# A change to a kernel

A Trainium2 kernel in Tile for eight cores. Each change is traced through the code before it is run; then its result is given, and at the end why.

## The inputs

From the reference program:

~~~python
kernel_name = 'mk_prb_d1_jaxref_r4_f01439'
_drawn_inputs = setup_float32
def setup_float32(seed: int=0):
    np.random.seed(seed)
    _w = jnp.asarray
    def _L0_attn_setup():
        import jax, jax.numpy as jnp
        import numpy as np
        D_MODEL = 256
        NUM_HEADS = 16
        D_K = D_MODEL // NUM_HEADS
        ROPE_THETA = 10000.0
        def _apply_rope(t):
            S, dk = (t.shape[-2], t.shape[-1])
            inv_freq = 1.0 / ROPE_THETA ** (jnp.arange(0, dk, 2) / dk)
            angles = jnp.outer(jnp.arange(S), inv_freq)
            cos = jnp.repeat(jnp.cos(angles), 2, axis=-1).astype(t.dtype)
            sin = jnp.repeat(jnp.sin(angles), 2, axis=-1).astype(t.dtype)
            t_even = t[..., 0::2]
            t_odd = t[..., 1::2]
            t_rot = jnp.stack([-t_odd, t_even], axis=-1).reshape(t.shape)
            return t * cos + t_rot * sin
        key = jax.random.key(0)
        kx, kq, kk, kv, ko = jax.random.split(key, 5)
        B, S = (4, 512)
        std = (2.0 / (D_MODEL + D_MODEL)) ** 0.5
        def w(k):
            return jax.random.truncated_normal(k, -3.0, 3.0, (D_MODEL, D_MODEL), jnp.float32) * std
        return {'x': jax.random.normal(kx, (B, S, D_MODEL), jnp.float32), 'Wq': w(kq), 'Wk': w(kk), 'Wv': w(kv), 'Wo': w(ko)}
    _L0_attn_in = _L0_attn_setup()
    def _L0_ffn_setup():
        import jax, jax.numpy as jnp
        import numpy as np
        B, S, H, E = (2, 512, 256, 16)
        key = jax.random.key(0)
        k0, k1, k2, k3 = jax.random.split(key, 4)
        tokens = jax.random.normal(k0, (B, S, H), dtype=jnp.float32)
        gate_w = jax.random.normal(k1, (E, H), dtype=jnp.float32) * H ** (-0.5)
        expert_w = jax.random.normal(k2, (E, H, H), dtype=jnp.float32) * H ** (-0.5)
        expert_b = jax.random.normal(k3, (E, H), dtype=jnp.float32) * 0.01
        return {'tokens': tokens, 'gate_w': gate_w, 'expert_w': expert_w, 'expert_b': expert_b}
    _L0_ffn_in = _L0_ffn_setup()
    _d = {'L0_attn_x': _L0_attn_in['x'], 'L0_attn_Wq': _L0_attn_in['Wq'], 'L0_attn_Wk': _L0_attn_in['Wk'], 'L0_attn_Wv': _L0_attn_in['Wv'], 'L0_attn_Wo': _L0_attn_in['Wo'], 'L0_ffn_gate_w': _L0_ffn_in['gate_w'], 'L0_ffn_expert_w': _L0_ffn_in['expert_w'], 'L0_ffn_expert_b': _L0_ffn_in['expert_b']}
    _x0 = _d['L0_attn_x']
    _d['L0_attn_x'] = jax.random.normal(jax.random.fold_in(jax.random.key(0), 1), (8, 1024, 256), dtype=_x0.dtype)
    del _x0
    return _d
def setup_float32(seed=0):
    import zlib
    import numpy as np
    out = dict(_drawn_inputs(seed))
    spreads = {}
    factors = {'L0_ffn_expert_b': 26.919}
    for name, (base, spread) in spreads.items():
        noise = np.random.default_rng([zlib.crc32(name.encode()), seed]).standard_normal(out[name].shape)
        drawn = base * np.exp(spread * noise) if base else spread * noise
        out[name] = jnp.asarray(drawn.astype(out[name].dtype))
    for name, factor in factors.items():
        out[name] = (out[name] * factor).astype(out[name].dtype)
    return out
def setup_inputs():
    return {k: jnp.asarray(v).astype(jnp.bfloat16) for k, v in setup_float32(0).items()}
~~~

## The kernel

This version passes the check below.

~~~python
import numpy as np
import concourse.bass as bass
from concourse import mybir
from contextlib import ExitStack
ACT = mybir.ActivationFunctionType
ALU = mybir.AluOpType
AX = mybir.AxisListType
BF = mybir.dt.bfloat16
F16 = mybir.dt.float16
F32 = mybir.dt.float32
U16 = mybir.dt.uint16
U32 = mybir.dt.uint32
I32 = mybir.dt.int32
CORES = ("core_a", "core_b", "hbm")
CAP = 192
NSLOT = 16 * CAP
PLAN = True
SAFE = 272.0
def input_shard_spec():
    return {"L0_attn_x": (CORES, None, None)}
def _consts():
    import ml_dtypes
    bf = ml_dtypes.bfloat16
    d = np.arange(16)
    inv = 1.0 / 10000.0 ** ((2 * (d // 2)) / 16.0)
    ang = np.arange(1024)[None, :] * inv[:, None]
    cos = np.cos(ang)
    sin = np.sin(ang) * np.where(d % 2 == 0, -1.0, 1.0)[:, None]
    tab = np.stack([np.tile(cos, (8, 1)), np.tile(sin, (8, 1)),
                    np.tile(cos * 0.25, (8, 1)), np.tile(sin * 0.25, (8, 1))], axis=1)
    tab = tab.reshape(128, 4, 4, 256).transpose(0, 2, 1, 3).astype(bf)
    p = np.arange(128)[:, None]
    m = np.arange(128)[None, :]
    head = p // 16 == np.arange(8)[None, :]
    cb = np.concatenate([
        np.eye(128),
        head.astype(float),
        head * 16.0,
        (p <= m).astype(float),
        (p < m).astype(float),
        np.broadcast_to(m % 16, (128, 128)),
        np.broadcast_to(np.arange(CAP)[None, :], (128, CAP)),
        np.where(m > p, -1e30, 0.0),
    ], axis=1).astype(bf)
    cf = np.concatenate([
        (p % 16 == m % 16).astype(float),
        head * 2.0,
        2.0 * (128 * np.arange(8)[None, :] + p),
        np.broadcast_to(np.arange(16)[None, :], (128, 16)),
        (p // 16 % 2 == np.arange(2)[None, :]).astype(float),
    ], axis=1).astype(np.float32)
    return tab, cb, cf
def kernel(tc, ins, outs):
    nc = tc.nc
    x_d = ins["L0_attn_x"][0].rearrange("(t p) d -> p t d", p=128)
    out = outs[0]
    tab_np, cb_np, cf_np = _consts()
    tab_d = nc.inline_tensor(tab_np, name="rope_tab")
    cb_d = nc.inline_tensor(cb_np, name="const_bf")
    cf_d = nc.inline_tensor(cf_np, name="const_f32")
    E = mybir.EngineType
    with ExitStack() as es:
        cst = es.enter_context(tc.sbuf_pool(name="cst", bufs=1))
        wk = es.enter_context(tc.sbuf_pool(name="wk", bufs=3))
        ptp = es.enter_context(tc.sbuf_pool(name="ptp", bufs=5))
        ps_s = es.enter_context(tc.psum_pool(name="ps_s", bufs=2))
        ps_v = es.enter_context(tc.psum_pool(name="ps_v", bufs=2))
        ps_m = es.enter_context(tc.psum_pool(name="ps_m", bufs=2))
        es.enter_context(tc.manual_schedule())
        V_, A_, P_, T_ = nc.vector, nc.scalar, nc.gpsimd, nc.tensor
        def misc(shape, dt):
            return ps_m.tile(shape, dt, name="m", tag="m")
        A_.preload_act_table_set("natural_log_exp_and_others")
        x = cst.tile([128, 8, 256], BF, name="x")
        xr = cst.tile([128, 8, 256], BF, name="xr")
        W = {}
        for nm in ("k", "q", "v", "o"):
            W[nm] = cst.tile([128, 2, 256], BF, name="w" + nm)
        cb = cst.tile([128, 848], BF, name="cb")
        tab = cst.tile([128, 4, 4, 256], BF, name="tab")
        cf = cst.tile([128, 162], F32, name="cf")
        gwT = cst.tile([128, 2, 16], BF, name="gwT")
        xT = cst.tile([128, 2, 1024], BF, name="xT")
        eb = cst.tile([1, 4096], BF, name="eb")
        ewT = cst.tile([128, 2, 4096], BF, name="ewT")
        y_d = nc.dram_tensor("y_rows", (NSLOT, 256), BF)
        def wsrc(nm):
            return ins["L0_attn_W" + nm].rearrange("(c p) o -> p c o", p=128)
        ld = nc.sync.dma_start
        ld(out=x[:, 0:2, :], in_=x_d[:, 0:2, :])
        ld(out=W["k"][:], in_=wsrc("k"))
        ld(out=W["q"][:], in_=wsrc("q"))
        ld(out=cb[:, 0:272], in_=cb_d[:, 0:272])
        ld(out=tab[:, 0], in_=tab_d[:, 0])
        ld(out=cf[:], in_=cf_d[:, :])
        ld(out=x[:, 2:8, :], in_=x_d[:, 2:8, :])
        ld(out=W["v"][:], in_=wsrc("v"))
        ld(out=tab[:, 1:4], in_=tab_d[:, 1:4])
        ld(out=cb[:, 272:848], in_=cb_d[:, 272:848])
        ld(out=W["o"][:], in_=wsrc("o"))
        ld(out=xr[:], in_=x_d)
        ld(out=eb[:], in_=ins["L0_ffn_expert_b"].rearrange("e d -> (e d)").unsqueeze(0))
        nc.sync.dma_start_transpose(out=xT[:], in_=ins["L0_attn_x"][0])
        nc.sync.dma_start_transpose(out=gwT[:], in_=ins["L0_ffn_gate_w"][:, :])
        for i in range(8):
            nc.sync.dma_start_transpose(out=ewT[:, :, 512 * i:512 * i + 512], in_=ins["L0_ffn_expert_w"].rearrange("e d h -> (e d) h")[512 * i:512 * i + 512, :])
        eye, blk, blk16, dmask, tri = cb[:, 0:128], cb[:, 128:136], cb[:, 136:144], cb[:, 144:272], cb[:, 272:400]
        mod16, colno, cmask = cb[:, 400:528], cb[:, 528:720], cb[:, 720:848]
        A16, blk2, tok2, iota16, par = cf[:, 0:128], cf[:, 128:136], cf[:, 136:144], cf[:, 144:160], cf[:, 160:162]
        eps = cst.tile([128, 1], F32, name="eps")
        V_.memset(eps[:], 1e-5)
        mhalf = cst.tile([128, 8], F32, name="mhalf")
        V_.memset(mhalf[:], -0.5)
        ones = cst.tile([128, 512], BF, name="ones")
        V_.memset(ones[:], 1.0)
        ind = cst.tile([128, 6], BF, name="ind")
        V_.memset(ind[:], 0.0)
        g = cst.tile([128, 4], F32, name="g")
        Q = cst.tile([128, 2, 1024], BF, name="Q")
        K = cst.tile([128, 2, 2, 1024], BF, name="K")
        V = cst.tile([128, 8, 16, 17], BF, name="V")
        pw = ps_v.tile([128, 512], F32, name="pv", tag="pv")
        def warm(n):
            for i in range(n):
                T_.matmul(pw[:], lhsT=ones[:, 0:128], rhs=ones[:], start=True, stop=True, skip_group_check=True)
        warm(10)
        for nm in ("k", "q"):
            Wr = cst.tile([128, 2, 256], BF, name="wr" + nm)
            src = W[nm][:].rearrange("p c (i two) -> p (c i) two", two=2)
            dst = Wr[:].rearrange("p c (i two) -> p (c i) two", two=2)
            P_.tensor_copy(out=dst[:, :, 0:1], in_=src[:, :, 1:2])
            P_.tensor_copy(out=dst[:, :, 1:2], in_=src[:, :, 0:1])
            W["r" + nm] = Wr
        st = cst.tile([128, 8, 6], F32, name="st")
        mv = cst.tile([128, 8, 2], F32, name="mv")
        rstd = cst.tile([128, 8], F32, name="rstd")
        lv = cst.tile([128, 8], F32, name="lv")
        xn = cst.tile([128, 8, 256], BF, name="xn")
        xnT = cst.tile([128, 1024, 2], BF, name="xnT")
        o_sb = cst.tile([128, 8, 256], BF, name="o_sb")
        y_sb = cst.tile([128, 8, 256], BF, name="y_sb")
        xm = cst.tile([128, 8, 256], F32, name="xm")
        def stats(ts):
            for t in ts:
                V_.bn_stats(out=st[:, t, :], in_=x[:, t, :])
                V_.bn_aggr(out=mv[:, t, :], in_=st[:, t, :])
            sl = slice(ts[0], ts[-1] + 1)
            if ts[0] == 0:
                A_.activation(lv[:, sl], mv[:, sl, 1], ACT.Ln, bias=eps[:])
                A_.activation(rstd[:, sl], lv[:, sl], ACT.Exp, scale=-0.5)
                return
            P_.tensor_scalar(out=lv[:, sl], in0=mv[:, sl, 1], scalar1=1e-5, scalar2=None, op0=ALU.add)
            P_.tensor_tensor(out=rstd[:, sl], in0=lv[:, sl], in1=mhalf[:, sl], op=ALU.pow)
        def norm(ts):
            for t in ts:
                V_.tensor_scalar(out=xn[:, t, :], in0=x[:, t, :], scalar1=mv[:, t, 0:1], scalar2=rstd[:, t:t + 1], op0=ALU.subtract, op1=ALU.mult)
        def flip(qr):
            p = misc([128, 2, 256], BF)
            for v in range(2):
                for c in range(2):
                    T_.transpose(p[:, c, 128 * v:128 * v + 128], xn[:, 2 * qr + v, 128 * c:128 * c + 128], eye)
            V_.tensor_copy(out=xnT[:, 256 * qr:256 * qr + 256, :].rearrange("p n c -> p c n"), in_=p[:])
        sqs, qraw = {}, {}
        def rope(qr, ki, c):
            nm = "kq"[ki]
            cs = slice(256 * qr, 256 * qr + 256)
            p = misc([128, 2, 256], F32)
            for b, w in enumerate((W[nm], W["r" + nm])):
                for ic in range(2):
                    T_.matmul(p[:, b, :], lhsT=w[:, ic, 128 * c:128 * c + 128], rhs=xnT[:, cs, ic], start=ic == 0, stop=ic == 1, skip_group_check=True)
            t12 = wk.tile([128, 2, 256], BF, name="t12")
            V_.tensor_tensor(out=t12[:], in0=p[:], in1=tab[:, qr, 2 * ki:2 * ki + 2, :], op=ALU.mult)
            if ki == 0:
                r = wk.tile([128, 256], BF, name="r")
                rv = r[:]
            else:
                if qr not in qraw:
                    qraw[qr] = wk.tile([128, 2, 256], BF, name="qraw")
                rv = qraw[qr][:, c, :]
            V_.tensor_tensor(out=rv, in0=t12[:, 0, :], in1=t12[:, 1, :], op=ALU.add)
            if qr not in sqs:
                sqs[qr] = wk.tile([128, 2, 2, 256], BF, name="sq")
            if ki == 0:
                for s_ in range(2):
                    if qr == 0:
                        A_.mul(K[:, s_, c, cs], rv, par[:, s_:s_ + 1])
                    else:
                        V_.tensor_scalar(out=K[:, s_, c, cs], in0=rv, scalar1=par[:, s_:s_ + 1], scalar2=None, op0=ALU.mult)
            if qr == 0 and ki == 1:
                A_.activation(sqs[qr][:, ki, c, :], rv, ACT.Square)
            else:
                P_.tensor_tensor(out=sqs[qr][:, ki, c, :], in0=rv, in1=rv, op=ALU.mult)
        def values(qr):
            p = misc([128, 2, 256], F32)
            for v in range(2):
                t = 2 * qr + v
                for ic in range(2):
                    T_.matmul(p[:, v, :], lhsT=xnT[:, 128 * t:128 * t + 128, ic], rhs=W["v"][:, ic, :], start=ic == 0, stop=ic == 1, skip_group_check=True)
            src = p[:].rearrange("p v (h d) -> p v h d", d=16)
            if qr <= 1:
                A_.copy(V[:, 2 * qr:2 * qr + 2, :, 0:16], src)
            else:
                V_.tensor_copy(out=V[:, 2 * qr:2 * qr + 2, :, 0:16], in_=src)
        def guard1(qr):
            p = misc([128, 2, 2, 16], F32)
            sq = sqs[qr]
            first = True
            for ki in range(2):
                for c in range(2):
                    for v in range(2):
                        T_.matmul(p[:, ki, v, 8 * c:8 * c + 8], lhsT=sq[:, ki, c, 128 * v:128 * v + 128], rhs=(blk, blk16)[ki],
                                  start=first, stop=(ki, c, v) == (1, 1, 1), skip_group_check=True)
                        first = False
            mx = wk.tile([128, 1], F32, name="mx")
            V_.tensor_reduce(out=mx[:], in_=p[:].rearrange("p a b c -> p (a b c)"), axis=AX.X, op=ALU.max)
            V_.tensor_scalar(out=ind[:, qr + 1:qr + 2], in0=mx[:], scalar1=SAFE, scalar2=indf[:, qr:qr + 1], op0=ALU.is_gt, op1=ALU.max)
            V_.tensor_copy(out=indf[:, qr + 1:qr + 2], in_=ind[:, qr + 1:qr + 2])
        def guard2(qr):
            p = misc([128, 1], F32)
            T_.matmul(p[:], lhsT=ones[:, 0:128], rhs=ind[:, qr + 1:qr + 2], start=True, stop=True)
            V_.tensor_scalar(out=g[:, qr:qr + 1], in0=p[:], scalar1=0.5, scalar2=None, op0=ALU.is_lt)
            V_.tensor_scalar(out=Q[:, :, 256 * qr:256 * qr + 256], in0=qraw[qr][:], scalar1=g[:, qr:qr + 1], scalar2=None, op0=ALU.mult)
        indf = cst.tile([128, 5], F32, name="indf")
        V_.memset(indf[:], 0.0)
        def hsj(h):
            return h % 2, h // 8, 32 * ((h % 8) // 2)
        class Unit:
            def __init__(self, qt0, heads, last=False):
                self.qt0, self.heads = qt0, heads
                self.pv = None
                self.kbs = [qt0, qt0 + 1] + list(range(qt0))
                self.n = {}
                self.pt = {}
                self.s = {}
            def scores(self, kb, fill=0):
                qs = max(self.qt0, kb)
                n = (self.qt0 + 2 - qs) * 128
                s = ps_s.tile([128, 2, 2, 256], F32, name="s", tag="s")
                while fill > 0:
                    w = min(fill, 512)
                    T_.matmul(s[:, 0].rearrange("p a n -> p (a n)")[:, 0:w], lhsT=ones[:, 0:128], rhs=ones[:, 0:w], start=True, stop=True, skip_group_check=True)
                    fill -= w
                for i in (0, 2, 1, 3):
                    s_, c, r = hsj(self.heads[i])
                    T_.matmul(s[:, i // 2, i % 2, 0:n], lhsT=K[r:r + 32, s_, c, 128 * kb:128 * kb + 128],
                              rhs=Q[r:r + 32, c, 128 * qs:128 * qs + n], start=True, stop=True, skip_group_check=True)
                self.s[kb] = s
            def exps(self, kb):
                qs = max(self.qt0, kb)
                n = (self.qt0 + 2 - qs) * 128
                s = self.s.pop(kb)
                pt = ptp.tile([128, 2, 2, 256], BF, name="pt", tag="pt")
                A_.activation(pt[:, :, :, 0:n], s[:, :, :, 0:n], ACT.Exp)
                self.pt[kb] = pt
            def mask(self, kb):
                if kb < self.qt0:
                    return None
                pt = self.pt[kb]
                if self.qt0 < 4:
                    P_.affine_select(out=pt[:, :, :, 0:128], in_=pt[:, :, :, 0:128], pattern=[[0, 2], [0, 2], [1, 128]],
                                     base=0, channel_multiplier=-1, compare_op=ALU.is_ge, fill=0.0)
                    return "pool"
                pm = pt[:].rearrange("p a b n -> p (a b) n")[:, :, 0:128]
                V_.tensor_tensor(out=pm, in0=pm, in1=dmask.unsqueeze(1).to_broadcast([128, 4, 128]), op=ALU.mult)
                return "dve"
            def pvs(self, kb):
                qs = max(self.qt0, kb)
                if self.pv is None:
                    self.pv = ps_v.tile([128, 2, 4, 17], F32, name="pv", tag="pv")
                pt = self.pt.pop(kb)
                for qt in range(qs, self.qt0 + 2):
                    for i, h in enumerate(self.heads):
                        T_.matmul(self.pv[:, qt - self.qt0, i, :], lhsT=pt[:, i // 2, i % 2, 128 * (qt - qs):128 * (qt - qs) + 128],
                                  rhs=V[:, kb, h, :], start=kb == self.kbs[0] and qt == qs and i == 0,
                                  stop=kb == self.kbs[-1] and qt == self.qt0 + 1 and i == 3, skip_group_check=True)
                if kb == self.kbs[-1]:
                    rec = wk.tile([128, 2, 4], F32, name="rec")
                    V_.reciprocal(rec[:], self.pv[:, :, :, 16])
                    ov = o_sb[:, self.qt0:self.qt0 + 2, 16 * self.heads[0]:16 * self.heads[0] + 64].rearrange("p t (h d) -> p t h d", d=16)
                    V_.tensor_tensor(out=ov, in0=self.pv[:, :, :, 0:16], in1=rec[:].unsqueeze(3).to_broadcast([128, 2, 4, 16]), op=ALU.mult)
        oTs = {}
        def fin1(t):
            p = misc([128, 2, 128], BF)
            for c in range(2):
                T_.transpose(p[:, c, :], o_sb[:, t, 128 * c:128 * c + 128], eye)
            oTs[t] = wk.tile([128, 2, 128], BF, name="oT", tag="oT%d" % (t % 2))
            V_.tensor_copy(out=oTs[t][:], in_=p[:])
        def fin2(t, k0=0, k1=5, pool=None):
            if k0 == 0:
                pos[t] = misc([128, 256], F32)
            po = pos[t]
            for k in range(k0, k1):
                if k == 0:
                    l, r = eye, xr[:, t, :]
                elif k < 3:
                    l, r = dg[t][:, k - 1, :], yg[:, k - 1, t, :]
                else:
                    l, r = oTs[t][:, k - 3, :], W["o"][:, k - 3, :]
                T_.matmul(po[:], lhsT=l, rhs=r, start=k == 0, stop=k == 4)
            if k1 == 5:
                V_.tensor_copy(out=y_sb[:, t, :], in_=po[:])
        pos, dg = {}, {}
        yg = cst.tile([128, 2, 8, 256], BF, name="yg")
        def diag(t):
            dg[t] = wk.tile([128, 2, 128], BF, name="dg")
            for k in range(2):
                V_.tensor_scalar(out=dg[t][:, k, :], in0=eye, scalar1=R["w2"][:, k, t:t + 1], scalar2=None, op0=ALU.mult)
        R = {}
        def tl(name, shape, dt):
            R[name] = cst.tile(shape, dt, name=name)
            return R[name]
        tl("S_sb", [128, 16], F32)
        def route1():
            pS = misc([128, 16], F32)
            for c in range(2):
                T_.matmul(pS[:], lhsT=ones[:, 0:128], rhs=gwT[:, c, :], start=c == 0, stop=c == 1)
            V_.tensor_copy(out=R["S_sb"][:], in_=pS[:])
        def route2():
            pl = misc([128, 8, 16], F32)
            for t in range(8):
                for c in range(2):
                    T_.matmul(pl[:, t, :], lhsT=xT[:, c, 128 * t:128 * t + 128], rhs=gwT[:, c, :], start=c == 0 and t == 0, stop=c == 1 and t == 7, skip_group_check=True)
            nrm, lg = tl("nrm", [128, 8, 16], F32), tl("lg", [128, 8, 16], F32)
            V_.tensor_tensor(out=nrm[:], in0=mv[:, :, 0:1].to_broadcast([128, 8, 16]), in1=R["S_sb"][:].unsqueeze(1).to_broadcast([128, 8, 16]), op=ALU.mult)
            V_.tensor_tensor(out=lg[:], in0=pl[:], in1=nrm[:], op=ALU.subtract)
            V_.tensor_tensor(out=lg[:], in0=lg[:], in1=rstd[:].unsqueeze(2).to_broadcast([128, 8, 16]), op=ALU.mult)
        def route3():
            lg = R["lg"]
            m8, i8 = tl("m8", [128, 8, 8], F32), tl("i8", [128, 8, 8], U32)
            for t in range(8):
                V_.max(out=m8[:, t, :], in_=lg[:, t, :])
                V_.max_index(out=i8[:, t, :], in_max=m8[:, t, :], in_values=lg[:, t, :])
        def route4():
            ef, OH, M = tl("ef", [128, 2, 8], F32), tl("OH", [128, 2, 8, 16], BF), tl("M", [128, 8, 16], BF)
            V_.tensor_copy(out=ef[:], in_=R["i8"][:, :, 0:2].rearrange("p t k -> p k t"))
            for k in range(2):
                V_.tensor_tensor(out=OH[:, k], in0=iota16.unsqueeze(1).to_broadcast([128, 8, 16]), in1=ef[:, k, :].unsqueeze(2).to_broadcast([128, 8, 16]), op=ALU.is_equal)
            V_.tensor_tensor(out=M[:], in0=OH[:, 0], in1=OH[:, 1], op=ALU.add)
        def route5(lo, hi):
            if lo == 0:
                R["pp"] = misc([128, 8, 16], F32)
            pp, M = R["pp"], R["M"]
            for t in range(lo, hi):
                for u in range(t + 1):
                    T_.matmul(pp[:, t, :], lhsT=tri if u == t else ones[:, 0:128], rhs=M[:, u, :], start=t == 0, stop=t == 7 and u == 7, skip_group_check=True)
        def route6():
            OH, ef, pp = R["OH"], R["ef"], R["pp"]
            rk = tl("rk", [128, 2, 8, 16], F32)
            for k in range(2):
                V_.tensor_tensor(out=rk[:, k], in0=pp[:], in1=OH[:, k], op=ALU.mult)
            rank, okm = tl("rank", [128, 2, 8], F32), tl("okm", [128, 2, 8], F32)
            V_.tensor_reduce(out=rank[:], in_=rk[:], axis=AX.X, op=ALU.add)
            V_.tensor_scalar(out=okm[:], in0=rank[:], scalar1=float(CAP), scalar2=None, op0=ALU.is_lt)
            slot, sd = tl("slot", [128, 2, 8], F32), tl("sd", [128, 2, 8], F32)
            V_.scalar_tensor_tensor(out=slot[:], in0=ef[:], scalar=float(CAP), in1=rank[:], op0=ALU.mult, op1=ALU.add)
            V_.scalar_tensor_tensor(out=sd[:], in0=slot[:], scalar=-4000.0, in1=okm[:], op0=ALU.add, op1=ALU.mult)
            si, li, lf = tl("si", [128, 2, 8], I32), tl("li", [128, 2, 2, 8], I32), tl("lf", [128, 2, 16], F32)
            V_.tensor_scalar(out=si[:], in0=sd[:], scalar1=4000.0, scalar2=None, op0=ALU.add)
            V_.tensor_scalar(out=li[:, 0], in0=si[:], scalar1=15, scalar2=None, op0=ALU.bitwise_and)
            V_.tensor_scalar(out=li[:, 1], in0=si[:], scalar1=4, scalar2=None, op0=ALU.logical_shift_right)
            V_.tensor_copy(out=lf[:], in_=li[:].rearrange("p a k t -> p a (k t)"))
        def route7(lo, hi):
            if lo == 0:
                R["pid"] = misc([128, CAP], F32)
            for kt in range(lo, hi):
                L = wk.tile([128, 128], BF, name="L")
                V_.tensor_scalar(out=L[:], in0=mod16, scalar1=R["lf"][:, 0, kt:kt + 1], scalar2=None, op0=ALU.is_equal)
                Rr = wk.tile([128, CAP], F16, name="Rr")
                V_.tensor_scalar(out=Rr[:], in0=colno, scalar1=R["lf"][:, 1, kt:kt + 1], scalar2=tok2[:, kt % 8:kt % 8 + 1], op0=ALU.is_equal, op1=ALU.mult)
                T_.matmul(R["pid"][:], lhsT=L[:], rhs=Rr[:], start=kt == 0, stop=kt == 15)
            if hi == 16:
                V_.tensor_copy(out=tl("ix", [128, CAP], U16)[:], in_=R["pid"][:])
        def route8():
            sc = tl("sc", [128, 2, 8], U32)
            V_.tensor_tensor(out=sc[:], in0=R["slot"][:], in1=R["okm"][:], op=ALU.mult)
        def route10():
            lg, m8 = R["lg"], R["m8"]
            ex, Z = tl("ex", [128, 8, 16], F32), tl("Z", [128, 2, 8], F32)
            V_.tensor_tensor(out=ex[:], in0=lg[:], in1=m8[:, :, 0:1].to_broadcast([128, 8, 16]), op=ALU.subtract)
            V_.tensor_tensor(out=Z[:, 1], in0=m8[:, :, 1], in1=m8[:, :, 0], op=ALU.subtract)
        def route11():
            ex, Z = R["ex"], R["Z"]
            A_.activation(ex[:], ex[:], ACT.Exp)
            A_.activation(Z[:, 1], Z[:, 1], ACT.Exp)
        def route12():
            ex, Z = R["ex"], R["Z"]
            w2, wf = tl("w2", [128, 2, 8], F32), tl("wf", [128, 2, 8], F32)
            V_.tensor_reduce(out=Z[:, 0], in_=ex[:], axis=AX.X, op=ALU.add)
            V_.reciprocal(wf[:, 0], Z[:, 0])
            V_.tensor_tensor(out=wf[:, 1], in0=wf[:, 0], in1=Z[:, 1], op=ALU.mult)
            V_.tensor_tensor(out=w2[:], in0=wf[:], in1=R["okm"][:], op=ALU.mult)
        xg = cst.tile([128, NSLOT, 2], BF, name="xg")
        def gather(i):
            P_.indirect_copy(xg[:, 512 * i:512 * i + 512, :], xnT[:], R["ix"][:, 32 * i:32 * i + 32], i_know_this_is_slow=True)
        def expert(m):
            p = misc([128, 256], F32)
            cuts = {0: ((0, 128, 0),), 1: ((0, 64, 0), (64, 128, 1)), 2: ((0, 128, 1),)}[m % 3]
            for lo, hi, de in cuts:
                e = 2 * (m // 3) + de
                for c in range(2):
                    T_.matmul(p[lo:hi, :], lhsT=xg[:, 128 * m + lo:128 * m + hi, c], rhs=ewT[:, c, 256 * e:256 * e + 256], start=c == 0, stop=False, skip_group_check=True)
                T_.matmul(p[lo:hi, :], lhsT=ones[0:1, 0:hi - lo], rhs=eb[0:1, 256 * e:256 * e + 256], start=False, stop=True, skip_group_check=True)
            if m % 3 == 0:
                R["yb"] = wk.tile([128, 3, 256], BF, name="yb")
            V_.tensor_scalar(out=R["yb"][:, m % 3, :], in0=p[:], scalar1=0.0, scalar2=None, op0=ALU.max)
            if m % 3 == 2:
                nc.sync.dma_start(out=y_d[128 * (m - 2):128 * (m + 1), :].rearrange("(i p) d -> p i d", p=128), in_=R["yb"][:])
        def pick(t, k):
            P_.indirect_dma_start(out=yg[:, k, t, :], out_offset=None, in_=y_d[:, :], in_offset=bass.IndirectOffsetOnAxis(ap=R["sc"][:, k, t:t + 1], axis=0))
        stats([0, 1])
        norm([0, 1])
        flip(0)
        warm(3)
        for c in range(2):
            rope(0, 0, c)
            warm(2)
            rope(0, 1, c)
            warm(2)
        values(0)
        warm(3)
        stats([2, 3])
        P_.memset(V[:, :, :, 16:17], 1.0)
        guard1(0)
        warm(3)
        norm([2, 3])
        guard2(0)
        warm(1)
        flip(1)
        warm(2)
        steps = []
        for ch in range(4):
            for h0 in (0, 4, 8, 12):
                u = Unit(2 * ch, [h0, h0 + 1, h0 + 2, h0 + 3])
                steps += [(u, kb) for kb in u.kbs]
        n = len(steps)
        cur = {"pe": 0.0, "dve": 0.0, "pool": 0.0, "act": 0.0}
        jobs = []
        def job(name, f, *a, dep=(), ph=(), cols=0, by=None, bank=False):
            jobs.append(dict(name=name, f=f, a=a, dep=dep, ph=ph, cols=cols, by=by, bank=bank))
        def q_jobs(qr, by):
            for ki, c in ((0, 0), (1, 0), (0, 1), (1, 1)):
                job("rope%d%d%d" % (qr, ki, c), rope, qr, ki, c, dep=("flip%d" % qr,), ph=(("pe", .53), ("dve", .85 if ki else 1.25), ("pool", .63)), cols=1024, by=by, bank=True)
            job("v%d" % qr, values, qr, dep=("flip%d" % qr,), ph=(("pe", .53), ("dve", .6) if qr > 1 else ("act", .48)), cols=1024, by=by, bank=True)
            job("ga%d" % qr, guard1, qr, dep=tuple("rope%d%d%d" % (qr, ki, c) for ki in range(2) for c in range(2)), ph=(("pe", .1), ("dve", .4)), by=by, bank=True)
            job("gb%d" % qr, guard2, qr, dep=("ga%d" % qr,), ph=(("pe", .02), ("dve", .4)), by=by, bank=True)
        def n_jobs(qr):
            ts = [2 * qr, 2 * qr + 1]
            job("st%d" % qr, stats, ts, ph=(("dve", .85), ("pool", 1.)))
            job("no%d" % qr, norm, ts, dep=("st%d" % qr,), ph=(("dve", .55),))
            job("flip%d" % qr, flip, qr, dep=("no%d" % qr,), ph=(("pe", .27), ("dve", .6)), cols=512, bank=True)
        q_jobs(1, 7)
        n_jobs(2)
        q_jobs(2, 23)
        n_jobs(3)
        job("r1", route1, ph=(("pe", .02), ("dve", .1)), bank=True)
        job("r2", route2, dep=("r1", "st3"), ph=(("pe", .45), ("dve", .7)), cols=256, bank=True)
        job("r3", route3, dep=("r2",), ph=(("dve", 1.4),))
        job("r4", route4, dep=("r3",), ph=(("dve", .8),))
        job("r10", route10, dep=("r3",), ph=(("dve", .3),))
        job("r5", route5, 0, 8, dep=("r4",), ph=(("pe", .95),), cols=576, bank="pp")
        job("r6", route6, dep=("r5",), ph=(("dve", 1.6),), bank="-pp")
        job("r11", route11, dep=("r10",), ph=(("act", .3),))
        for i in range(4):
            job("r7%d" % i, route7, 4 * i, 4 * i + 4, dep=("r6",) if i == 0 else ("r7%d" % (i - 1),), ph=(("dve", 1.6), ("pe", .4)) + ((("dve", .3),) if i == 3 else ()), cols=768, bank="pid" if i == 0 else ("-pid" if i == 3 else False))
        job("r8", route8, dep=("r6",), ph=(("dve", .1),))
        job("r12", route12, dep=("r11", "r6"), ph=(("dve", .4),))
        for i in range(6):
            job("ga_%d" % i, gather, i, dep=("r73", "flip3"), ph=(("pool", 2.95),))
        q_jobs(3, 47)
        for m in range(24):
            job("ex%d" % m, expert, m, dep=("ga_%d" % ((128 * m + 127) // 512),) + (("ex%d" % (m - 1),) if m else ()), ph=(("pe", .4 if m % 3 != 1 else .8), ("dve", .34)), cols=512 if m % 3 != 1 else 1024, bank=True)
        for t in range(8):
            for k in range(2):
                job("pk%d%d" % (t, k), pick, t, k, dep=("ex23", "st_y"), ph=(("pool", .96),))
        for t in range(6):
            job("di%d" % t, diag, t, dep=("r12", "pk%d0" % t), ph=(("dve", .3),))
            job("f1%d" % t, fin1, t, dep=("di%d" % t,), ph=(("pe", .13), ("dve", .34)), cols=256, bank=True)
            job("f2%d" % t, fin2, t, dep=("f1%d" % t, "pk%d1" % t, "ch%d" % (t // 2)), ph=(("pe", .66), ("dve", .34)), cols=1280, bank=True)
        for t in (6, 7):
            job("di%d" % t, diag, t, dep=("r12", "pk%d0" % t), ph=(("dve", .3),))
        SEM, S_T, PV_T = .15, .27, .22
        fin_t = {"flip1": 0.0, "st_y": 0.0}
        hold, banks = {}, [0.0, 0.0]
        exp_end, s_rdy, p_rdy, log = {-1: 0.0}, {}, {}, []
        def try_job(j, limit):
            if not all(d in fin_t for d in j["dep"]):
                return False
            t = max([fin_t[d] for d in j["dep"]] + [0.0])
            b = None
            if j["bank"] and str(j["bank"])[0] != "-":
                b = min((x for x in (0, 1) if x not in hold.values()), key=lambda x: banks[x], default=None)
                if b is None:
                    return False
                t = max(t, banks[b])
            c2, tt = dict(cur), t
            for k, (e, d) in enumerate(j["ph"]):
                start = max(c2[e], tt)
                if start - c2[e] > .3 and k == 0 and start > limit - .5 * d:
                    return False
                c2[e] = start + d
                tt = c2[e] + SEM
                if e == "pe" and c2[e] > limit + .1:
                    return False
                if e == "act" and start > limit - .2:
                    return False
                if e == "dve" and start > limit + .3:
                    return False
                if e == "pool" and start > limit + 1.0:
                    return False
            cur.update(c2)
            if isinstance(j["bank"], str):
                if j["bank"][0] == "-":
                    banks[hold.pop(j["bank"][1:])] = tt
                else:
                    hold[j["bank"]] = b
            elif b is not None:
                banks[b] = tt
            fin_t[j["name"]] = tt
            if j["name"] == "ex23":
                fin_t["st_y"] = tt + 2.5
            return True
        def run_jobs(limit, until=None):
            out = []
            while True:
                for j in jobs:
                    if try_job(j, limit):
                        jobs.remove(j)
                        out.append(j)
                        j["f"](*j["a"])
                        break
                else:
                    if until is None or until in fin_t:
                        return out
                    limit += .3
                if until is not None and until in fin_t:
                    return out
        need = {0: None, 8: "gb1", 24: "gb2", 48: "gb3"}
        def emit_scores(i):
            u, kb = steps[i]
            if need.get(i):
                log.append((i, "force", [j["name"] for j in run_jobs(cur["pe"], need[i])]))
                cur["pe"] = max(cur["pe"], fin_t[need[i]])
            w = .5 if kb == u.qt0 + 1 else 1.0
            u.scores(kb, 0)
            cur["pe"] = max(cur["pe"], exp_end.get(i - 2, 0) + SEM) + S_T * w
            s_rdy[i] = cur["pe"] + SEM
        emit_scores(0)
        for i in range(n + 2):
            if i + 1 < n:
                emit_scores(i + 1)
            if i < n:
                u, kb = steps[i]
                u.exps(kb)
                cur["act"] = max(cur["act"], s_rdy[i]) + (.478 if kb == u.qt0 + 1 else .904)
                exp_end[i] = cur["act"]
            if 1 <= i <= n:
                u, kb = steps[i - 1]
                p_rdy[i - 1] = exp_end[i - 1] + SEM
                e = u.mask(kb)
                if e:
                    cur[e] = max(cur[e], p_rdy[i - 1]) + (.34 if e == "dve" else .58)
                    p_rdy[i - 1] = cur[e] + SEM
            if i < n:
                log.append((i, round(cur["act"], 2), round(cur["pe"], 2), round(cur["dve"], 2), round(cur["pool"], 2), [j["name"] for j in run_jobs(exp_end[i])]))
            if i >= 2:
                u, kb = steps[i - 2]
                u.pvs(kb)
                cur["pe"] = max(cur["pe"], p_rdy[i - 2]) + PV_T
                if kb == u.kbs[-1]:
                    cur["dve"] = max(cur["dve"], cur["pe"] + SEM) + .34
                    if u.heads[0] == 12:
                        fin_t["ch%d" % (u.qt0 // 2)] = cur["dve"] + SEM
        if PLAN:
            for l in log:
                print("P", l)
            print("P left", [j["name"] for j in jobs])
        for j in jobs:
            j["f"](*j["a"])
        for t in (6, 7):
            fin1(t)
        for t in (6, 7):
            fin2(t)
        every = cst.tile([128, 8, 8, 256], BF, name="every")
        with tc.collective(replica_groups=[list(range(8))], shared_outs=[every[:]], sems=1) as cc:
            (recv,) = cc.sems
            inc = cc.remote_dma_broadcast_einops(every[:].rearrange("p r t d -> p r (t d)"), y_sb[:].rearrange("p t d -> p (t d)"), remote_sem=recv, repeat="R p f -> S p R f")
            cc.wait_inc(recv, inc, acquire=[every[:]])
        for r in range(8):
            nc.sync.dma_start(out=out[r].rearrange("(t p) d -> p t d", p=128), in_=every[:, r])
~~~

## The check

Each version is built for the chip and then run in the instruction-level simulator with its race detector on. The run must end, and the outputs must be finite and agree with the reference within bounds. A version can fail by a data race, a semaphore race, a deadlock, NaN or inf, wrong values, a read of memory that it has not written, or a refusal by the build. The simulator fills memory that was never written with NaN and refuses most reads of bytes that still belong to an earlier tile. Tile gives a tile its slot at its first write; tiles of one tag take their slots in the order in which the code first writes them, while other ready work may be reordered; a deadlock over slots is found when the kernel is built.

## Change 1, to the kernel above

~~~diff
--- before.py
+++ after.py
@@ -256,7 +256,7 @@
                 if kb < self.qt0:
                     return None
                 pt = self.pt[kb]
-                if self.qt0 < 4:
+                if self.qt0 == 2 or (self.qt0 == 0 and kb == 0):
                     P_.affine_select(out=pt[:, :, :, 0:128], in_=pt[:, :, :, 0:128], pattern=[[0, 2], [0, 2], [1, 128]],
                                      base=0, channel_multiplier=-1, compare_op=ALU.is_ge, fill=0.0)
                     return "pool"
@@ -499,7 +499,7 @@
                     return False
                 c2[e] = start + d
                 tt = c2[e] + SEM
-                if e == "pe" and c2[e] > limit + .1:
+                if e == "pe" and c2[e] > limit + .3:
                     return False
                 if e == "act" and start > limit - .2:
                     return False
@@ -520,9 +520,19 @@
                 fin_t["st_y"] = tt + 2.5
             return True
         def run_jobs(limit, until=None):
-            out = []
+            out, only = [], None
+            if until is not None:
+                deps = {j["name"]: j["dep"] for j in jobs}
+                only, todo = set(), [until]
+                while todo:
+                    d = todo.pop()
+                    if d in deps and d not in only:
+                        only.add(d)
+                        todo += deps[d]
             while True:
                 for j in jobs:
+                    if only is not None and j["name"] not in only:
+                        continue
                     if try_job(j, limit):
                         jobs.remove(j)
                         out.append(j)
~~~

### Trace

1. The diff, hunk by hunk.
 - `mask`: the Pool branch's test goes from `self.qt0 < 4` to `self.qt0 == 2 or (self.qt0 == 0 and kb == 0)`. The case qt0=0, kb=1 moves to the VectorE multiply by `dmask`. It touches `pt` and `cb[:, 144:272]`.
 - `try_job`: the pe bound goes from `limit + .1` to `limit + .3`. It alters only which jobs are emitted when, so the order of `m`-tag tiles.
 - `run_jobs`: with `until` set, only `until` and the transitive members of its `dep` are tried; the others are skipped. It touches the emission order of every job at the forced points, steps 8, 24 and 48.

2. Mask at qt0=0, kb=1. `exps` gives qs=1, n=128, and writes `pt[:, :, :, 0:128]`. The new path reads `pm = pt[...][:, :, 0:128]`, exactly the bytes written. Both operands are bf16 in SBUF starting at partition 0, and the output is the input in place at the same addresses. Does `dmask` hold the same mask? It is `(p <= m)`, keys on partitions and queries on columns. The affine_select keeps `m - p >= 0`. The two are equal.

3. Could inf times 0 give NaN on this path, where the select would have put 0.0? `guard2` zeroes Q where the indicator exceeds `SAFE = 272.0`. The sums compare |k|² and 16·|q/4|² = |q|² with 272, so a score is at most 272/4 = 68, and exp(68) is finite in bf16. `dmask` is loaded by `ld(out=cb[:, 0:272], ...)` ahead of all of this. The first hunk closes. The caller books `"dve"` correctly from the returned string.

4. Step numbers. ch=0 has 4 units of kbs [0, 1]: steps 0 to 7. ch=1 has [2, 3, 0, 1] four times: steps 8 to 23. ch=2 has 24 steps, 24 to 47; ch=3 has 32, 48 to 79. `need` matches: 8, 24, 48.

5. What does the forced set hold for `gb1`? `gb1` depends on `ga1`, which depends on `rope100`, `rope110`, `rope101` and `rope111`; these depend on `flip1`, which is preset in `fin_t` and is no job. So `only` is at most {gb1, ga1, four ropes}. `v1` is declared `dep=("flip%d" % qr,)` and nothing names it as a dependency, so `v1` is not in the set. `values(1)` is the only writer of `V[:, 2:4, :, 0:16]`. Does something else emit `v1` before V is read?

6. The first reader: step 8 is unit qt0=2, kb=2. Its `pvs` runs at i=10 and uses `rhs=V[:, kb, h, :]`, all 17 columns of V[:, 2]. Column 16 comes from `P_.memset(V[:, :, :, 16:17], 1.0)`; columns 0:16 must come from `v1`. So `v1` has to be emitted in a normal `run_jobs(exp_end[i])` for i = 0 to 10, the last being just before that `pvs`.

7. The first trip by hand. `emit_scores(0)`: pe = .15 + .27 = .42, s_rdy .57. `emit_scores(1)`: pe = .555. `exps(0)`: act = .57 + .904 = 1.474 = exp_end[0], which is the limit. `rope100`: pe to 1.085, dve 1.235 to 2.485, pool start 2.635 > 2.474, refused. `rope110`: dve to 2.085, pool start 2.235, accepted. Next `rope100`, `rope101`, `rope111`: dve start 2.085 > 1.774, refused. `v1`: pe to 1.615, within 1.774; then its second phase is `("act", .48)` because `qr > 1` is false. Its start is max(1.474, 1.765) = 1.765, and `start > limit - .2` is 1.765 > 1.274. Refused.

8. Does a later normal trip accept it? The loop sets `cur["act"] = max(...) + ...`, then `exp_end[i] = cur["act"]`, and calls `run_jobs(exp_end[i])`. So the limit equals `cur["act"]` on entry, on every trip. Any act phase has `start = max(c2[e], tt) >= cur["act"] = limit`, always above `limit - .2`. In this loop `limit` does not grow, since `until is None` returns. Hence no job with an act phase can ever be emitted by a normal call, on any trip. The pe relaxation to .3 does not help, since the act test is separate.

9. The remaining route is a forced call, where `limit += .3` grows past the act clock. In the earlier code all jobs were tried there, so `v1`, which stands ahead of `ga1` in the list, could be taken. Now `if only is not None and j["name"] not in only: continue` skips it at step 8. At 24 the set is at most gb2, ga2, rope2xx, flip2, no2, st2; at 48 it is the same for 3. `v1` is in none.

10. So `v1` is left to `for j in jobs: j["f"](*j["a"])` after the whole step loop. By then `pvs` of steps 8 onwards, including kb=2 and 3 of every later unit, has been emitted against V[:, 2:4]. Could Tile order the late write ahead of the reads? Dependencies are tracked from the traced accesses, so a read traced first makes the later write a write-after-read. The read at i=10 takes bytes that nothing has written. `V` is one tile of a bufs=1 pool, partly written by `v0` and the ones column, so it already has its slot and the read is not blocked for lack of one.

11. Other jobs the same hunk affects. `r11` is act-only, so it too goes to the leftovers; `r12` and the `di` jobs follow it there. The leftover loop keeps list order, `r11`, `r12`, then `di`, so those stay ordered. `v2` and `v3` have a dve phase and may be taken normally. `r2` reads all of `mv` while naming, of the stats jobs, `st3` alone, but `st2` is in gb2's set at step 24 and is ahead of `st3` in the list, so it is done first. The `hold` map: `pp` is released by `r6` before `r70` may take `pid`, so in the model one bank always stays free for the forced jobs.

12. What does the read bring? The simulator's never-written bytes are NaN; only if the read were let through would the matmul into `self.pv` carry them through `o_sb` to the output. The cause, and the earliest event, is the read of the unwritten V columns. NaN in an output would be its consequence.

13. Weighing: the mask hunk and the bound hunk close. The `only` filter drops `v1` from every place that could have emitted it in time, independent of the timing numbers, because the limit equals the act clock. The forecast is a read of never-written `V[:, 2, :, 0:16]` by the matmuls of step 8, with the resulting NaN as the alternative form of report.

Verdict before the run: it reads memory that it has not written, or goes out of bounds (chance of passing: 3 in 100).

### Result

The version read memory that it had not written, or went out of bounds.

~~~text
concourse.bass_interp.WorkerFailure: Worker process crashed during simulation: 1 (exit code 1), 2 (exit code 1), 3 (exit code 1), 4 (exit code 1), 5 (exit code 1), 6 (exit code 1), 7 (exit code 1), 8 (exit code 1)
Worker 1 raised RuntimeError: Attempt to read data for sbuf tensor V_162 (id: 26) accessed memory that's partially uninitialized
(The other workers' errors are in this exception's `raised`, and on stderr.)
~~~

## Trying a fix

Steps 5 and 8 to 10 found this: the message's V_162 (id 26) is tile `V`, whose unwritten part is `V[:, 2:4, :, 0:16]`. A dependency path from `gb1` to `v1` brings it in; merely adding it to `only` could still let `gb1` end the loop first.

~~~diff
--- before.py
+++ after.py
@@ -443,5 +443,5 @@
             job("v%d" % qr, values, qr, dep=("flip%d" % qr,), ph=(("pe", .53), ("dve", .6) if qr > 1 else ("act", .48)), cols=1024, by=by, bank=True)
             job("ga%d" % qr, guard1, qr, dep=tuple("rope%d%d%d" % (qr, ki, c) for ki in range(2) for c in range(2)), ph=(("pe", .1), ("dve", .4)), by=by, bank=True)
-            job("gb%d" % qr, guard2, qr, dep=("ga%d" % qr,), ph=(("pe", .02), ("dve", .4)), by=by, bank=True)
+            job("gb%d" % qr, guard2, qr, dep=("ga%d" % qr, "v%d" % qr), ph=(("pe", .02), ("dve", .4)), by=by, bank=True)
         def n_jobs(qr):
             ts = [2 * qr, 2 * qr + 1]
~~~

`gb1`, `gb2` and `gb3` now pull `v1`, `v2` and `v3` into `only` and cannot precede them, so V is written before steps 8, 24 and 48. The forced limit grows by .3 until the act test admits `v1`, so the loop ends. No tile or byte is added. `r11` stays in the leftovers, ahead of `r12` and `di`. The remaining risk is a fault of the new emission order over `m` tiles, judged small. Chance of passing: 90 in 100.

The patched version passed the check.

The run confirms that forcing `v1` ahead of `gb1` removes the uninitialized read and that no further fault shows; it was not run on a chip. It cures the fault, though `guard2` reads no `V`, so each `gb` job gives up being emitted before its `v` job. The same edge for `v2` and `v3` was not tested alone. `route2` reads all of `mv` yet, of the stats jobs, declares only `st3`, and `pick` reads `sc` without naming `r8`; list order covers both.

## Why change 1 failed

The rule that decides the case is one of emission order: a read traced before the only write of its bytes takes unwritten memory, and Tile makes the later write wait for the read. It comes from the code's emission order and from the message. Before change 1, no dependency protected these lines; the forced call at step 8 tried every job, with `v1` listed ahead of `ga1`, while its limit grew.

A chip would be harmed (not run): the attention matmuls would take whatever bytes lie there instead of the values of tokens 256 to 511.

The trace in hindsight. The forecast was right. Steps 5, 8 and 9 decided it. The first trip recounts to the same numbers: limit 1.474, `rope110` accepted with its Pool start at 2.235, `v1` refused with its ACT start at 1.765 against 1.274. Step 11's reason for `st2` before `st3` is thin, since `st3` may be emitted before step 24; list order with identical phases is what closes it. The result settles step 13's open doubt: the simulator stopped at the read, before any NaN in an output. The `r11` delay in step 11 was no fault: the patched version leaves that job among the leftovers and passes.

To carry over. When a planner that emits instructions is narrowed to the dependencies of one target, list the writes that the following code reads without a declared dependency, and check that some remaining call can still emit each of them in time.
